# A change to a kernel

A Trainium2 kernel in raw Bass. Each change is traced through the code before it is run; then its result is given, and at the end why.

## The inputs

From the reference program:

~~~python
kernel_name = 'mk_gnn_preln_d4_gnn_r8_2d5fc3'
~~~

The reference program's inputs, by name, type and shape:

~~~text
x: float32 [6250, 64]
src: int32 [200000]
dst: int32 [200000]
edge_attr_32: float32 [200000, 32]
L0_gnn_W1: float32 [64, 64]
L0_gnn_b1: float32 [64]
L0_gnn_W2: float32 [64, 64]
L0_gnn_b2: float32 [64]
L1_gnn_We_k: float32 [64, 1, 64]
L1_gnn_We_b: float32 [1, 64]
L1_gnn_Ws_k: float32 [64, 64]
L1_gnn_Ws_b: float32 [64]
L1_gnn_Wr_k: float32 [64, 1, 64]
L1_gnn_Wr_b: float32 [1, 64]
L1_gnn_Wa_k: float32 [64, 1]
L1_gnn_Wa_b: float32 [1]
L2_gnn_w_self1: float32 [64, 64]
L2_gnn_b_self1: float32 [64]
L2_gnn_w_s2d1: float32 [64, 64]
L2_gnn_b_s2d1: float32 [64]
L2_gnn_w_d2s1: float32 [64, 64]
L2_gnn_b_d2s1: float32 [64]
L2_gnn_w_self2: float32 [64, 64]
L2_gnn_b_self2: float32 [64]
L2_gnn_w_s2d2: float32 [64, 64]
L2_gnn_b_s2d2: float32 [64]
L2_gnn_w_d2s2: float32 [64, 64]
L2_gnn_b_d2s2: float32 [64]
L3_gnn_W1n: float32 [64, 128]
L3_gnn_b1n: float32 [128]
L3_gnn_W2n: float32 [128, 64]
L3_gnn_b2n: float32 [64]
L3_gnn_W1e: float32 [32, 64]
L3_gnn_b1e: float32 [64]
L3_gnn_W2e: float32 [64, 64]
L3_gnn_b2e: float32 [64]
L3_gnn_res_w: float32 [1]
L3_gnn_dp_scale: float32 [1]
L3_gnn_gamma: float32 [64]
L3_gnn_beta: float32 [64]
~~~

## The kernel

This version passes the check below. Parts that the changes do not touch are left out, as marked.

~~~python
from contextlib import ExitStack
import concourse.bass as bass
from concourse import mybir
ALU = mybir.AluOpType
ACT = mybir.ActivationFunctionType
AX_X = mybir.AxisListType.X
F32 = mybir.dt.float32
BF16 = mybir.dt.bfloat16
I32 = mybir.dt.int32
P = 128
N_NODES, D, E_EDGES, DE = 6250, 64, 200000, 32
NT = 49
NP = NT * P
NB = 7
NBLK = NT // NB
BW = NB * P
SPLIT = (4 * P, (NB - 4) * P)
GT = 8
GE = GT * P
G = -(-E_EDGES // GE)
EP = G * GE
T = G * GT
GH = G // 2
SHIFT = 13
# ... lines 25 to 30 stand in the diff
assert G % RB == 0
assert NP >= N_NODES and G % 2 == 0 and GE + NP <= PITCH and LESS > GE
class Steps:
    def __init__(self, eng, sem, base=0, turn=0, per=0):
        self.eng, self.sem, self.base, self.turn, self.per, self.n = eng, sem, base, turn, per, 0
    def did(self, instruction, by=1):
        instruction.then_inc(self.sem, by)
        self.n += by
    def wait(self):
        self.eng.wait_ge(self.sem, self.turn * self.per + self.base + self.n)
    def link(self, instruction):
        self.did(instruction)
        self.wait()
def prefetch_row(dram, row, width):
    return dram.rearrange("(a n) -> a n", a=1)[:, bass.ds(row, width)].to_broadcast([P, width])
def build_program(nc, a, out, dbg):
    top = ExitStack()
    passing = {"scope": ExitStack(), "numbers": []}
    def sem(name, keep=False):
        if keep:
            return top.enter_context(nc.semaphore(name))
        handle = passing["scope"].enter_context(nc.semaphore(name))
        passing["numbers"].append(handle)
        return handle
# ... lines 55 to 61 left out
            numbers = numbers[n:]
        nc.all_engine_barrier()
        passing["scope"].close()
        passing["scope"], passing["numbers"] = ExitStack(), []
    def turns(eng, turn):
        turn(0, True)
        with eng.Fori(1, G // RB) as i:
            turn(i, False)
# ... lines 70 to 75 stand in the diff
    adj_rows = adj_d.rearrange("(d s) o -> d (s o)", s=PITCH)
    send_d = dram("send_d", (NP, 2 * D), F32)
    recv_d = dram("recv_d", (NP, D), F32)
    recvz_d = dram("recvz_d", (EP + NP, D), F32)
    emb_d = dram("emb_d", (G, P, GT * D), F32)
    part_d = dram("part_d", (EP, D), F32)
    gate_d = dram("gate_d", (G, P, GT * D), F32)
    xt_d = dram("xt_d", (NP, D), F32)
    lin_d = dram("lin_d", (EP,), F32)
    wgt_d = dram("wgt_d", (EP,), F32)
    def keep(name, shape, dt):
        return top.enter_context(nc.sbuf_tensor(name, shape, dt))
# ... lines 88 to 92 left out
    src_c = keep("src_c", [P, T], I32)
    dst_c = keep("dst_c", [P, T], F32)
    ident = keep("ident", [P, P], F32)
    identb = keep("identb", [P, P], BF16)
    deg_in = keep("deg_in", [P, NT], F32)
    deg_out = keep("deg_out", [P, NT], F32)
    norm_in = keep("norm_in", [P, NT], F32)
    norm_out = keep("norm_out", [P, NT], F32)
    half_in = keep("half_in", [P, NT], F32)
    half_out = keep("half_out", [P, NT], F32)
# ... lines 103 to 108 stand in the diff
        def sb(name, shape, dt):
            return c.enter_context(nc.sbuf_tensor(name, shape, dt))
        dst_ci = sb("dst_ci", [P, T], I32)
        lin_s = sb("lin_s", [P, T], I32)
        lin_t = sb("lin_t", [P, T], I32)
        key_l = sb("key_l", [P, T], I32)
# ... lines 115 to 123 stand in the diff
                sp.dma_start(lin_s[:], a["src_lin"]).then_inc(ld, 16)
                sp.dma_start(lin_t[:], a["dst_lin"]).then_inc(ld, 16)
# ... lines 126 to 137 stand in the diff
                        sp.dma_start(firsts[0:GH, h, :], ends[:, h, :, 0]).then_inc(st2, 16)
                        sp.dma_start(last_id[0:GH, h, :], ends[:, h, :, P - 1]).then_inc(st2, 16)
                sp.wait_ge(st2, 64)
                sp.wait_ge(ld, 80)
            @block.scalar
            def _(act):
# ... lines 144 to 151 stand in the diff
                pool.wait_ge(ids, 1)
                nc.gpsimd.affine_select(out=ident[:], in_=ident[:], compare_op=ALU.not_equal, fill=1.0, base=0,
                                        pattern=[[-1, P]], channel_multiplier=1).then_inc(ids, 1)
# ... lines 155 to 172 stand in the diff
        key_row = sb("key_row", [P, 2, GE], I32)
        key_c = sb("key_c", [P, T], I32)
        key_ck = sb("key_ck", [P, T], I32)
        dst_k = sb("dst_k", [P, T], I32)
        earlier = sb("earlier", [P, 2 * GE - P], F32)
        junk = sb("junk", [P, GT, GE], BF16)
        tally = sb("tally", [P, 2, GT], F32)
        again = sb("again", [P, 2, GT], I32)
        slot = sb("slot", [P, 2, GT], I32)
        count = sb("count", [P, 2, GT], BF16)
        dump = sb("dump", [P, 2, GT], I32)
        zero_f = sb("zero_f", [P, 8 * GT * D], F32)
        attr = sb("g_attr", [DE + 1, RB, GE], F32)
        w1 = sb("g_w1", [DE + 1, P], F32)
        w2 = sb("g_w2", [P, D], F32)
        b2 = sb("g_b2", [1, GT, D], F32)
        one_r = sb("g_one", [1, P], F32)
        hid = sb("g_hid", [P, 2, GE], F32)
        gates = sb("g_gates", [P, RB, GT * D], F32)
        ps_1 = c.enter_context(nc.psum_tensor("ps_1", [P, 2, 2, 512], F32))
        ps_e = c.enter_context(nc.psum_tensor("ps_e", [P, 2, 512], F32))
        wl, prep, h1, relued, gated, moved = (sem(n) for n in ("g_w", "g_prep", "g_h1", "g_relu", "g_gated", "g_moved"))
        attr_in = [sem(f"g_attr{b}") for b in range(RB)]
        stored = [sem(f"g_st{b}") for b in range(RB)]
# ... lines 197 to 341 stand in the diff
    with ExitStack() as c:
        def sb(name, shape, dt):
            return c.enter_context(nc.sbuf_tensor(name, shape, dt))
        R_IN = 3
        blk = sb("blk", [P, R_IN, NB, BW], BF16)
        blkT = sb("blkT", [P, R_IN, NB, BW], BF16)
        in_part = sb("in_part", [P, NT, NBLK], F32)
        out_part = sb("out_part", [P, NT, NBLK], F32)
        psT = [c.enter_context(nc.psum_tensor(f"psT{j}", [P, BW], BF16)) for j in range(NB)]
        loaded = [sem(f"t_load{q}") for q in range(R_IN)]
        stored = [sem(f"t_store{q}") for q in range(R_IN)]
        turned, moved, summed, degs = sem("t_turned"), sem("t_moved"), sem("t_summed"), sem("t_degs")
# ... lines 354 to 356 left out
        with nc.Block() as block:
# ... lines 358 to 370 left out
            def _(pe):
                def turn(i, first):
                    for C in range(NBLK):
                        pe.wait_ge(loaded[C % R_IN], i * (16 * uses[C % R_IN]) + 16 * (C // R_IN + 1))
                        for j in range(NB):
                            if not (first and C == 0):
                                pe.wait_ge(moved, i * (NBLK * NB) + ((C - 1) * NB + j + 1))
                            for t in range(NB):
                                mm = nc.tensor.transpose(psT[j][:, t * P:(t + 1) * P],
# ... lines 380 to 415 left out
    with ExitStack() as c:
        def sb(name, shape, dt):
            return c.enter_context(nc.sbuf_tensor(name, shape, dt))
# ... lines 419 to 423 left out
        first = sb("first", [P, NT], F32)
# ... lines 425 to 434 left out
        vs, pl, mm_s, rooted = sem("n_dve"), sem("n_pool"), sem("n_pe"), sem("n_root")
        with nc.Block() as block:
            @block.gpsimd
            def _(pool):
                nc.gpsimd.memset(upto[:], 1.0).then_inc(pl, 1)
                nc.gpsimd.iota(spare[:], pattern=[[P, NT]], base=EP, channel_multiplier=1).then_inc(pl, 1)
                pool.wait_ge(pl, 2)
                nc.gpsimd.affine_select(out=upto[:], in_=upto[:], compare_op=ALU.is_ge, fill=0.0, base=0,
                                        pattern=[[1, P]], channel_multiplier=-1).then_inc(pl, 1)
            @block.tensor
            def _(pe):
                pe.wait_ge(pl, 3)
                pe.wait_ge(vs, 1)
                nc.tensor.matmul(ps_in[:], upto[:], deg_in[:], start=True, stop=True)
                nc.tensor.matmul(ps_tot[:], ones[:], deg_in[:], start=True, stop=True).then_inc(mm_s, 1)
            @block.scalar
            def _(act):
                act.wait_ge(vs, 3)
                nc.scalar.sqrt(rt[:], cl[:]).then_inc(rooted, 1)
# ... lines 454 to 512 left out
                def _(act):
                    act.wait_ge(vs, 6)
                    nc.scalar.sqrt(std[:], var[:]).then_inc(rooted, 1)
# ... lines 516 to 535 left out
        sem(n, keep=True) for n in ("s_used", "s_high", "s_low", "s_made", "s_taken", "s_weights", "s_chain"))
    sweeps = [0]
    def sweep(matrix, weight, scale, accumulate):
# ... lines 539 to 543 left out
        with ExitStack() as c:
            ring = c.enter_context(nc.sbuf_tensor(f"ring{n}", [P, RING, NB, BW], BF16))
            high = c.enter_context(nc.sbuf_tensor(f"high{n}", [P, BW], F32))
            low = c.enter_context(nc.sbuf_tensor(f"low{n}", [P, SPLIT[0]], F32))
# ... lines 548 to 633 left out
                def _(sp):
                    for r, name in enumerate(biases):
                        sp.dma_start(rows[:, r, :], row_of(name)).then_inc(ld, 16)
                @block.vector
                def _(dve):
                    dve.wait_ge(ld, 16 * len(biases))
                    work(Steps(dve, vs), rows)
# ... lines 641 to 656 left out
    def node_product(tag, width, fill, local=(), stores=(), hidden=False, prepare=None, extra_bias=None, factor=None):
# ... lines 658 to 660 left out
            def sb(name, shape, dt=F32):
                return c.enter_context(nc.sbuf_tensor(name + tag, shape, dt))
# ... lines 663 to 673 left out
                hid = sb("hid", [P, 2, 512])
# ... lines 675 to 691 left out
                    def turn(i):
                        sp.wait_ge(taken, i + 1)
                        for cols, rows in stores:
                            sp.dma_start(rows[bass.ds(i * BW, BW), :].rearrange("(t p) d -> p t d", p=P),
                                         stage[:, :, cols]).then_inc(stored, 16)
# ... lines 697 to 788 left out
    def dst_rows(g):
        return dstf_d[1:EP + 1].rearrange("(a n) -> a n", a=1)[:, bass.ds(g * GE, GE)].to_broadcast([P, GE])
# ... lines 791 to 794 left out
            def sb(name, shape, dt=F32):
                return c.enter_context(nc.sbuf_tensor(name + tag, shape, dt))
# ... lines 797 to 809 left out
                def _(sp):
                    view = part_d.rearrange("(h g p k) d -> h g p (k d)", h=2, p=P, k=GT)
                    for h in range(2):
                        sp.dma_start(last_row[0:GH, h, :], view[h, :, P - 1, :]).then_inc(ld, 16)
                @block.gpsimd
                def _(pool):
                    nc.gpsimd.iota(iota_i[:], pattern=[[1, P]], base=0, channel_multiplier=0).then_inc(pl, 1)
                    nc.gpsimd.iota(node0_i[:], pattern=[[P, NT]], base=0, channel_multiplier=0).then_inc(pl, 1)
                    for t in range(NT):
                        nc.gpsimd.indirect_dma_start(y_sb[:, t, :], None, part_d,
                                                     bass.IndirectOffsetOnAxis(ap=end_row[:, t:t + 1], axis=0)).then_inc(got, 16)
# ... lines 821 to 892 left out
        for dst, src in ((wcat[0:D, D:2 * D], a["L1_gnn_We_k"].rearrange("f h d -> f (h d)")),
                         (wcat[D:D + 1, D:2 * D], a["L1_gnn_We_b"]),
                         (wcat[0:D, 2 * D:3 * D], a["L1_gnn_Wr_k"].rearrange("f h d -> f (h d)")),
                         (wcat[D:D + 1, 2 * D:3 * D], a["L1_gnn_Wr_b"]),
                         (extra["weT"][:], a["L1_We_T"]),
                         (extra["ws"][:], a["L1_gnn_Ws_k"]),
# ... lines 899 to 929 left out
        def sb(name, shape, dt=F32):
            return c.enter_context(nc.sbuf_tensor(name, shape, dt))
        idx = sb("e_idx", [P, RB, GT], I32)
        sent = sb("sent", [P, RB, GT, 2 * D])
        drow = sb("drow", [P, RB, GE])
        zrow = sb("zrow", [P, RB, GT * D])
        same = sb("same", [P, 2, GT, P])
# ... lines 937 to 944 left out
        rowed = [sem(f"a_row{b}") for b in range(RB)]
        stored = [sem("a_st0"), sem("a_st1")]
        wl, fetched, consts, packed, compared, summed, bent, exped, mids, logged, inverted, chain, dotted, done = (
            sem(f"a_{n}") for n in ("w", "idx", "consts", "packed", "same", "sum", "bent", "exp", "mids", "logged", "inverted",
                                    "chain", "dotted", "done"))
# ... lines 950 to 956 left out
                def turn(i, first):
                    for b in range(RB):
                        if not first:
                            sp.wait_ge(summed, i * RB + (b + 1 - RB))
                        sp.dma_start(drow[:, b, :], dst_rows(i * RB + b)).then_inc(rowed[b], 16)
                        sp.dma_start(zrow[:, b, :], part_rows(recvz_d, i * RB + b)).then_inc(rowed[b], 16)
# ... lines 963 to 1001 left out
                def turn(i, first):
                    for b in range(RB):
                        arguments(i, b, first)
                        if not (first and b < 2):
                            dots(i if b >= 2 else i - 1, (b - 2) % RB, first and b < 4)
# ... lines 1007 to 1035 left out
                def turn(i, first):
                    for b in range(RB):
                        front(i, b, first)
                        back(i, b)
                        if not (first and b < 3):
                            take(i if b >= 3 else i - 1, (b - 3) % RB)
# ... lines 1042 to 1113 left out
        def sb(name, shape, dt=F32):
            return c.enter_context(nc.sbuf_tensor(name, shape, dt))
# ... lines 1116 to 1119 left out
        run, ends_v, segmax, expo = (sb(n, [P, T]) for n in ("run", "ends_v", "segmax", "expo"))
# ... lines 1121 to 1124 left out
        one = sb("one", [1, 1])
        ps_g = c.enter_context(nc.psum_tensor("ps_g", [1, 2, P], F32))
        ps_c1 = c.enter_context(nc.psum_tensor("ps_c1", [P, 1], F32))
        turned, moved, st, ld, vs, pe_row, pe_col, ex, wst, wld, back_t = (
            sem(n) for n in ("m_turned", "m_moved", "m_store", "m_load", "m_dve", "m_row", "m_col", "m_exp", "m_wst", "m_wld",
                             "m_back"))
# ... lines 1131 to 1223 left out
    with ExitStack() as c:
        def sb(name, shape, dt=F32):
            return c.enter_context(nc.sbuf_tensor(name, shape, dt))
        drow = sb("w_drow", [P, RB, GE])
        emb = sb("w_emb", [P, RB, GT * D])
        same = sb("w_same", [P, RB, GT, P])
        part = sb("w_part", [P, RB, GT * D])
        ps_p = c.enter_context(nc.psum_tensor("ps_p", [P, RB, 512], F32))
        loaded = [sem(f"w_load{b}") for b in range(RB)]
        stored = [sem(f"w_st{b}") for b in range(RB)]
        weighed, summed, moved = sem("w_weighed"), sem("w_summed"), sem("w_moved")
# ... lines 1235 to 1290 left out
    def sage_fill(n):
        def fill(sp, wcat, wl, extra):
# ... lines 1293 to 1318 left out
    norm_phase("3", None, False)
    def hidden_fill(sp, wcat, wl, extra):
        sp.dma_start(wcat[0:D, :], a["L3_gnn_W1n"]).then_inc(wl, 16)
        sp.dma_start(wcat[D:D + 1, :], a["L3_gnn_b1n"].rearrange("(a n) -> a n", a=1)).then_inc(wl, 16)
        return 2
    node_product("n3", D, hidden_fill, stores=[(slice(0, D), xt_d)], hidden=True)
    with ExitStack() as c:
        def sb(name, shape, dt=F32):
# ... lines 1327 to 1343 stand in the diff
                def turn(i, first):
                    for b in range(RB):
# ... lines 1346 to 1352 stand in the diff
                turns(sp, turn)
            @block.gpsimd
            def _(pool):
                def turn(i, first):
                    for b in range(RB):
                        pool.wait_ge(fetched, i * RB + (b + 1))
                        pool.nop(nofuse=True)
                        if not first:
                            pool.wait_ge(msgs, i * RB + (b + 1 - RB))
                            pool.nop(nofuse=True)
                        for k in range(GT):
                            nc.gpsimd.indirect_dma_start(
                                xg[:, b, k, :], None, xt_d,
                                bass.IndirectOffsetOnAxis(ap=idx[:, b, k:k + 1], axis=0)).then_inc(gathered[b], 16)
# ... lines 1367 to 1382 stand in the diff
                        if not last:
                            nc.vector.tensor_copy(idx[:, b, :], src_c[:, bass.ds((g + RB) * GT, GT)]).then_inc(fetched, 1)
                        dve.wait_ge(loaded[b], i * 16 + 16)
                        nc.vector.tensor_mul(msg[:, b, :], gates[:, b, :], xg[:, b].rearrange("p k d -> p (k d)")) \
                            .then_inc(msgs, 1)
                turn(0, True)
                with dve.Fori(1, G // RB - 1) as i:
                    turn(i, False)
# ... lines 1391 to 1407 stand in the diff
                    for b in range(RB):
                        act.wait_ge(summed, i * RB + (b + 1))
                        if not first:
                            act.wait_ge(stored[b], i * 16)
                        nc.scalar.copy(part[:, b, :], ps_p[:, b, :]).then_inc(moved, 1)
                        act.wait_ge(moved, i * RB + (b + 1))
                        act.dma_start(part_rows(part_d, i * RB + b), part[:, b, :]).then_inc(stored[b], 16)
                turns(act, turn)
                for b in range(RB):
                    act.wait_ge(stored[b], 16 * (G // RB))
    end_phase()
    with ExitStack() as c:
        rows = c.enter_context(nc.sbuf_tensor("rows3", [P, 2, D], F32))
        res = c.enter_context(nc.sbuf_tensor("res3", [P, 1], F32))
        mean, var, std, rstd = (c.enter_context(nc.sbuf_tensor(n, [P, NT], F32)) for n in ("mean4", "var4", "std4", "rstd4"))
        wl = sem("f_w", keep=True)
        with nc.Block() as block:
            @block.sync
            def _(sp):
                sp.dma_start(rows[:, 0, :], row_of("L3_gnn_gamma")).then_inc(wl, 16)
                sp.dma_start(rows[:, 1, :], row_of("L3_gnn_beta")).then_inc(wl, 16)
                sp.dma_start(res[:], row_of("L3_gnn_res_w", 1)).then_inc(wl, 16)
                sp.wait_ge(wl, 48)
# ... lines 1431 to 1441 left out
        done, vs, rooted = sem("f_done"), sem("f_dve"), sem("f_root")
        full = N_NODES // P
        with nc.Block() as block:
            @block.scalar
            def _(act):
                nc.scalar.sqrt(std[:], var[:]).then_inc(rooted, 1)
# ... lines 1448 to 1458 left out
            def _(sp):
                if out is not None:
                    sp.wait_ge(done, 1)
                    sp.dma_start(out[0:full * P, :].rearrange("(t p) d -> p t d", p=P), x_sb[:, 0:full, :]).then_inc(wl, 16)
                    sp.dma_start(out[full * P:N_NODES, :], x_sb[0:N_NODES - full * P, full, :]).then_inc(wl, 16)
                    sp.wait_ge(wl, 48 + 32)
# ... lines 1465 to 1477 left out
                    n += 16
            sp.wait_ge(s, n)
    if "scope" in dbg:
        dbg["scope"].close()
    top.close()
def layout(inputs):
    import numpy as np
    arrays = {k: np.ascontiguousarray(v) for k, v in inputs.items() if k.startswith("L")}
# ... lines 1486 to 1494 stand in the diff
    attr = np.zeros((DE, EP), np.float32)
    attr[:, :E_EDGES] = np.asarray(inputs["edge_attr_32"]).T
    arrays["attr_T"] = attr
    arrays["L1_We_T"] = np.ascontiguousarray(
        np.concatenate([np.asarray(inputs["L1_gnn_We_k"]).reshape(D, D), np.asarray(inputs["L1_gnn_We_b"])]).T)
    return arrays
def kernel(**inputs):
# ... lines 1502 to 1512 left out
~~~

## The check

Each version is built for the chip and then run in the instruction-level simulator with its race detector on. The run must end, and the outputs must be finite and agree with the reference within bounds. A version can fail by a data race, a semaphore race, a deadlock, NaN or inf, wrong values, a read of memory that it has not written, or a refusal by the build. The simulator fills memory that was never written with NaN and refuses most reads of bytes that still belong to an earlier tile.

## Change 1, to the kernel above

~~~diff
--- before.py
+++ after.py
@@ -25,6 +25,7 @@
 PITCH = 1 << SHIFT
 TAG = 0x40000000
 LESS = 2048.0
+SHORT = 256
 EPS = 1e-5
 BIG = 1e30
 RB = 4
@@ -70,6 +71,7 @@
     def dram(name, shape, dt):
         return nc.dram_tensor(name, shape, dt).ap()
     key_d = dram("key_d", (EP,), I32)
+    dst2_d = dram("dst2_d", (2, EP), BF16)
     dstf_d = dram("dstf_d", (EP + 2,), F32)
     adj_d = dram("adj_d", (NP * PITCH, 1), BF16)
     adjT_d = dram("adjT_d", (NP, NP), BF16)
@@ -103,6 +105,7 @@
     end_row = keep("end_row", [P, NT], I32)
     start_row = keep("start_row", [P, NT], I32)
     own_end = keep("own_end", [P, NT], F32)
+    long_i = keep("long_i", [1, 1], I32)
     first_id = keep("first_id", [P, 2, GT], I32)
     last_id = keep("last_id", [P, 2, GT], F32)
     with ExitStack() as c:
@@ -115,9 +118,19 @@
         key_k = sb("key_k", [P, T], I32)
         dstf_l = sb("dstf_l", [P, T], F32)
         minus1 = sb("minus1", [P, 2], F32)
+        far_i = sb("far_i", [P, T], I32)
+        far = sb("far", [P, T], F32)
+        same_far = sb("same_far", [P, T], F32)
+        any_far = sb("any_far", [P, 1], F32)
+        one_c = sb("one_c", [P, 1], F32)
+        long_f = sb("long_f", [1, 1], F32)
+        ps_long = c.enter_context(nc.psum_tensor("ps_long", [1, 1], F32))
+        dst2_i = sb("dst2_i", [P, 2, T], I32)
+        dst2_l = sb("dst2_l", [P, 2, T], BF16)
         zero_b = sb("zero_b", [P, NP], BF16)
         firsts = sb("firsts", [P, 2, GT], F32)
-        ld, st, zr, vs, ids, st2 = (sem(n) for n in ("p_load", "p_store", "p_zeroed", "p_dve", "p_ident", "p_bounds"))
+        ld, st, zr, vs, ids, st2, fld, fs, fm = (sem(n) for n in (
+            "p_load", "p_store", "p_zeroed", "p_dve", "p_ident", "p_bounds", "p_far_load", "p_far", "p_long"))
         with nc.Block() as block:
             @block.sync
             def _(sp):
@@ -126,12 +139,19 @@
                 sp.dma_start(src_c[:], a["src_col"]).then_inc(ld, 16)
                 sp.dma_start(dst_ci[:], a["dst_col"]).then_inc(ld, 16)
                 sp.dma_start(x_sb[:], a["x"].rearrange("(t p) d -> p t d", p=P)).then_inc(ld, 16)
-                sp.wait_ge(vs, 6)
+                sp.wait_ge(fs, 1)
+                flat = a["dst_lin"].rearrange("p j -> (p j)")
+                sp.dma_start(far_i[0:P - 1, :], flat[SHORT:SHORT + (P - 1) * T].rearrange("(p j) -> p j", j=T)).then_inc(fld, 16)
+                sp.dma_start(far_i[P - 1:P, 0:T - SHORT],
+                             flat[SHORT + (P - 1) * T:EP].rearrange("(a j) -> a j", a=1)).then_inc(fld, 16)
+                sp.wait_ge(vs, 9)
+                for r in range(2):
+                    sp.dma_start(dst2_d[r].rearrange("(p j) -> p j", p=P), dst2_l[:, r, :]).then_inc(st, 16)
                 sp.dma_start(key_d.rearrange("(p j) -> p j", p=P), key_l[:]).then_inc(st, 16)
                 sp.dma_start(dstf_d[1:EP + 1].rearrange("(p j) -> p j", p=P), dstf_l[:]).then_inc(st, 16)
                 sp.dma_start(dstf_d[0:1].rearrange("(a j) -> a j", a=1), minus1[0:1, 0:1]).then_inc(st, 16)
                 sp.dma_start(dstf_d[EP + 1:EP + 2].rearrange("(a j) -> a j", a=1), minus1[0:1, 1:2]).then_inc(st, 16)
-                sp.wait_ge(st, 64)
+                sp.wait_ge(st, 96)
                 ends = dstf_d[1:EP + 1].rearrange("(h g k p) -> g h k p", h=2, k=GT, p=P)
                 with nc.allow_non_contiguous_dma(reason="one number of each tile"):
                     for h in range(2):
@@ -144,8 +164,12 @@
                 act.wait_ge(vs, 1)
                 with act.Fori(0, NT) as i:
                     act.dma_start(adj_rows[bass.ds(i * P, P), 0:NP], zero_b[:]).then_inc(zr, 16)
-                act.dma_start(adj_rows[0:1, NP:NP + GE], zero_b[0:1, 0:GE]).then_inc(zr, 16)
+                act.dma_start(adj_rows[0:2, NP:NP + GE], zero_b[0:2, 0:GE]).then_inc(zr, 16)
                 act.wait_ge(zr, 16 * (NT + 1))
+            @block.tensor
+            def _(pe):
+                pe.wait_ge(fs, 5)
+                nc.tensor.matmul(ps_long[:], any_far[:], one_c[:], start=True, stop=True).then_inc(fm, 1)
             @block.gpsimd
             def _(pool):
                 nc.gpsimd.memset(ident[:], 0.0).then_inc(ids, 1)
@@ -155,18 +179,32 @@
             @block.vector
             def _(dve):
                 s = Steps(dve, vs)
+                fars = Steps(dve, fs)
+                fars.did(nc.vector.memset(far_i[:], -1))
+                fars.did(nc.vector.memset(one_c[:], 1.0))
                 s.did(nc.vector.memset(zero_b[:], 0.0))
                 s.did(nc.vector.memset(minus1[:], -1.0))
                 dve.wait_ge(ld, 80)
+                s.did(nc.vector.tensor_scalar(dst2_i[:, 0, :], lin_t[:], -32, None, ALU.bitwise_and))
+                s.did(nc.vector.tensor_scalar(dst2_i[:, 1, :], lin_t[:], 31, None, ALU.bitwise_and))
                 s.link(nc.vector.tensor_scalar(key_k[:], lin_t[:], SHIFT, TAG, ALU.logical_shift_left, ALU.bitwise_or))
                 s.did(nc.vector.tensor_tensor(key_l[:], key_k[:], lin_s[:], ALU.bitwise_or))
+                s.did(nc.vector.tensor_copy(dst2_l[:], dst2_i[:]))
                 s.did(nc.vector.tensor_copy(dstf_l[:], lin_t[:]))
                 s.did(nc.vector.tensor_copy(dst_c[:], dst_ci[:]))
                 dve.wait_ge(ids, 2)
                 s.did(nc.vector.tensor_copy(identb[:], ident[:]))
+                dve.wait_ge(fld, 32)
+                fars.link(nc.vector.tensor_copy(far[:], far_i[:]))
+                fars.link(nc.vector.tensor_tensor(same_far[:], far[:], dstf_l[:], ALU.is_equal))
+                fars.link(nc.vector.tensor_reduce(any_far[:], same_far[:], AX_X, ALU.max))
+                dve.wait_ge(fm, 1)
+                fars.link(nc.vector.tensor_scalar_min(long_f[:], ps_long[:], 1.0))
+                fars.did(nc.vector.tensor_copy(long_i[:], long_f[:]))
                 dve.wait_ge(st2, 64)
                 s.did(nc.vector.tensor_copy(first_id[0:GH], firsts[0:GH]))
     end_phase()
+    long_flag = nc.values_load(long_i[0:1, 0:1], min_val=0, max_val=1)
     with ExitStack() as c:
         def sb(name, shape, dt):
             return c.enter_context(nc.sbuf_tensor(name, shape, dt))
@@ -197,145 +235,163 @@
         ld0, vs0 = sem("b_load0"), sem("b_dve0")
         rows = [sem("b_row0"), sem("b_row1")]
         pool0, zr2 = sem("b_pool0"), sem("b_zeroed")
-        vs1, landed, ready = sem("b_dve"), sem("b_landed", keep=True), sem("b_ready")
-        with nc.Block() as block:
-            @block.sync
-            def _(sp):
-                sp.dma_start(dst_k[:], a["dst_col"]).then_inc(ld0, 16)
-                row = lambda n: a[n].rearrange("(a n) -> a n", a=1)
-                for half in range(2):
-                    sp.dma_start(w1[0:DE, half * D:(half + 1) * D], a["L3_gnn_W1e"]).then_inc(wl, 16)
-                    sp.dma_start(w1[DE:DE + 1, half * D:(half + 1) * D], row("L3_gnn_b1e")).then_inc(wl, 16)
-                    sp.dma_start(w2[half * D:(half + 1) * D, :], a["L3_gnn_W2e"]).then_inc(wl, 16)
-                for k in range(GT):
-                    sp.dma_start(b2[:, k, :], row("L3_gnn_b2e")).then_inc(wl, 16)
-                for b in range(2):
-                    sp.dma_start(key_row[:, b, :], prefetch_row(key_d, b * GE, GE)).then_inc(rows[b], 16)
-                with sp.Fori(1, G // 2) as i:
+        vs1, ready = sem("b_dve"), sem("b_ready")
+        landed = [sem(f"b_landed{half}", keep=True) for half in range(2)]
+        def build(short):
+            def group(i, b):
+                return i + b * GH if short else i * 2 + b
+            def window(k):
+                return (max(0, k * P - SHORT), min(GE, k * P + P + SHORT)) if short else (0, GE)
+            with nc.Block() as block:
+                @block.sync
+                def _(sp):
+                    sp.dma_start(dst_k[:], a["dst_col"]).then_inc(ld0, 16)
+                    row = lambda n: a[n].rearrange("(a n) -> a n", a=1)
+                    for half in range(2):
+                        sp.dma_start(w1[0:DE, half * D:(half + 1) * D], a["L3_gnn_W1e"]).then_inc(wl, 16)
+                        sp.dma_start(w1[DE:DE + 1, half * D:(half + 1) * D], row("L3_gnn_b1e")).then_inc(wl, 16)
+                        sp.dma_start(w2[half * D:(half + 1) * D, :], a["L3_gnn_W2e"]).then_inc(wl, 16)
+                    for k in range(GT):
+                        sp.dma_start(b2[:, k, :], row("L3_gnn_b2e")).then_inc(wl, 16)
                     for b in range(2):
-                        sp.wait_ge(ready, i * 2 + (b - 1))
-                        sp.dma_start(key_row[:, b, :], prefetch_row(key_d, (i * 2 + b) * GE, GE)).then_inc(rows[b], 16)
-                for b in range(2):
-                    sp.wait_ge(rows[b], 16 * (G // 2))
-            @block.scalar
-            def _(act):
-                act.wait_ge(vs0, 4)
-                zrows = (EP + NP) // P
-                zv = recvz_d.rearrange("(p r) d -> p (r d)", p=P)
-                step = 8 * GT
-                n = 0
-                for r in range(0, zrows, step):
-                    w = min(step, zrows - r)
-                    act.dma_start(zv[:, r * D:(r + w) * D], zero_f[:, 0:w * D]).then_inc(zr2, 16)
-                    n += 1
-                def attributes(g, b):
-                    act.dma_start(attr[0:DE, b, :], a["attr_T"][:, bass.ds(g * GE, GE)]).then_inc(attr_in[b], 16)
-                def turn(i, first, last=False):
+                        sp.dma_start(key_row[:, b, :], prefetch_row(key_d, group(0, b) * GE, GE)).then_inc(rows[b], 16)
+                    with sp.Fori(1, G // 2) as i:
+                        for b in range(2):
+                            sp.wait_ge(ready, i * 2 + (b - 1))
+                            sp.dma_start(key_row[:, b, :], prefetch_row(key_d, group(i, b) * GE, GE)).then_inc(rows[b], 16)
+                    for b in range(2):
+                        sp.wait_ge(rows[b], 16 * (G // 2))
+                @block.scalar
+                def _(act):
+                    act.wait_ge(vs0, 4)
+                    zrows = (EP + NP) // P
+                    zv = recvz_d.rearrange("(p r) d -> p (r d)", p=P)
+                    step = 8 * GT
+                    n = 0
+                    for r in range(0, zrows, step):
+                        w = min(step, zrows - r)
+                        act.dma_start(zv[:, r * D:(r + w) * D], zero_f[:, 0:w * D]).then_inc(zr2, 16)
+                        n += 1
+                    def attributes(g, b):
+                        act.dma_start(attr[0:DE, b, :], a["attr_T"][:, bass.ds(g * GE, GE)]).then_inc(attr_in[b], 16)
+                    def turn(i, first, last=False):
+                        for b in range(RB):
+                            g = i * RB + b
+                            act.wait_ge(h1, i * RB + (b + 1))
+                            if not last:
+                                attributes(g + RB, b)
+                            if not (first and b < 2):
+                                act.wait_ge(gated, i * RB + (b - 1))
+                            nc.scalar.activation(hid[:, b % 2, :], ps_1[:, b % 2].rearrange("p a n -> p (a n)"), ACT.Relu) \
+                                .then_inc(relued, 1)
+                            act.wait_ge(gated, i * RB + (b + 1))
+                            if not first:
+                                act.wait_ge(stored[b], i * 16)
+                            nc.scalar.copy(gates[:, b, :], ps_e[:, b % 2, :]).then_inc(moved, 1)
+                            act.wait_ge(moved, i * RB + (b + 1))
+                            act.dma_start(gate_d[bass.ds(g, 1)].rearrange("a p f -> p (a f)"), gates[:, b, :]).then_inc(stored[b], 16)
                     for b in range(RB):
-                        g = i * RB + b
-                        act.wait_ge(h1, i * RB + (b + 1))
-                        if not last:
-                            attributes(g + RB, b)
-                        if not (first and b < 2):
-                            act.wait_ge(gated, i * RB + (b - 1))
-                        nc.scalar.activation(hid[:, b % 2, :], ps_1[:, b % 2].rearrange("p a n -> p (a n)"), ACT.Relu) \
-                            .then_inc(relued, 1)
-                        act.wait_ge(gated, i * RB + (b + 1))
-                        if not first:
-                            act.wait_ge(stored[b], i * 16)
-                        nc.scalar.copy(gates[:, b, :], ps_e[:, b % 2, :]).then_inc(moved, 1)
-                        act.wait_ge(moved, i * RB + (b + 1))
-                        act.dma_start(gate_d[bass.ds(g, 1)].rearrange("a p f -> p (a f)"), gates[:, b, :]).then_inc(stored[b], 16)
-                for b in range(RB):
-                    attributes(b, b)
-                turn(0, True)
-                with act.Fori(1, G // RB - 1) as i:
-                    turn(i, False)
-                turn(G // RB - 1, False, True)
-                for b in range(RB):
-                    act.wait_ge(stored[b], 16 * (G // RB))
-                act.wait_ge(zr2, 16 * n)
-            @block.tensor
-            def _(pe):
-                pe.wait_ge(prep, 4)
-                def turn(i, first):
+                        attributes(b, b)
+                    turn(0, True)
+                    with act.Fori(1, G // RB - 1) as i:
+                        turn(i, False)
+                    turn(G // RB - 1, False, True)
                     for b in range(RB):
-                        pe.wait_ge(attr_in[b], i * 16 + 16)
-                        if not (first and b < 2):
-                            pe.wait_ge(relued, i * RB + (b - 1))
-                        for half in range(2):
-                            mm = nc.tensor.matmul(ps_1[:, b % 2, half, :], w1[:], attr[:, b, half * 512:(half + 1) * 512],
-                                                  start=True, stop=True)
-                        mm.then_inc(h1, 1)
-                        pe.wait_ge(relued, i * RB + (b + 1))
-                        if not (first and b < 2):
-                            pe.wait_ge(moved, i * RB + (b - 1))
-                        nc.tensor.matmul(ps_e[:, b % 2, :], one_r[:], b2[:].rearrange("a k d -> a (k d)"), start=True, stop=False)
-                        for k in range(GT):
-                            mm = nc.tensor.matmul(ps_e[:, b % 2, k * D:(k + 1) * D], hid[:, b % 2, k * P:(k + 1) * P], w2[:],
-                                                  start=False, stop=k == GT - 1)
-                        mm.then_inc(gated, 1)
-                turns(pe, turn)
-            @block.vector
-            def _(dve):
-                s = Steps(dve, vs0)
-                dve.wait_ge(ld0, 16)
-                s.link(nc.vector.tensor_scalar(key_ck[:], dst_k[:], SHIFT, TAG, ALU.logical_shift_left, ALU.bitwise_or))
-                s.did(nc.vector.tensor_tensor(key_c[:], key_ck[:], src_c[:], ALU.bitwise_or))
-                s.did(nc.vector.memset(earlier[:], 1.0))
-                s.link(nc.vector.memset(zero_f[:], 0.0))
-                nc.vector.memset(attr[DE:DE + 1], 1.0).then_inc(prep, 1)
-                nc.vector.memset(one_r[:], 1.0).then_inc(prep, 1)
-                dve.wait_ge(wl, 16 * (6 + GT))
-                nc.vector.tensor_scalar_mul(w1[:, D:P], w1[:, D:P], -1.0).then_inc(prep, 1)
-                nc.vector.tensor_scalar_mul(w2[D:P, :], w2[D:P, :], -0.1).then_inc(prep, 1)
-                dve.wait_ge(pool0, 2)
-                def turn(i, first):
-                    t = Steps(dve, vs1, turn=i, per=5 * 2)
-                    for b in range(2):
-                        dve.wait_ge(rows[b], i * 16 + 16)
-                        for k in range(GT):
-                            col = bass.ds((i * 2 + b) * GT + k, 1)
-                            w = earlier[:, GE - P - k * P:2 * GE - P - k * P]
-                            last = nc.vector.scalar_tensor_tensor(
-                                out=junk[:, k, :], in0=key_row[:, b, :].bitcast(F32), scalar=key_c[:, col].bitcast(F32),
-                                in1=w, op0=ALU.is_equal, op1=ALU.mult, accum_out=tally[:, b, k:k + 1])
-                        t.link(last)
-                        t.did(nc.vector.tensor_scalar(again[:, b, :], tally[:, b, :], LESS, None, ALU.is_ge))
-                        if not first:
-                            dve.wait_ge(landed, (i * 2 + (b - 1)) * 16 * GT)
-                        t.did(nc.vector.tensor_copy(count[:, b, :], tally[:, b, :]))
-                        t.link(nc.vector.tensor_scalar(slot[:, b, :], key_c[:, bass.ds((i * 2 + b) * GT, GT)], TAG - 1, None,
-                                                       ALU.bitwise_and))
-                        dve.nop(nofuse=True)
-                        t.did(nc.vector.copy_predicated(slot[:, b, :], again[:, b, :], dump[:, b, :]))
-                        t.wait()
-                        dve.sem_inc(ready, 1)
-                turn(0, True)
-                with dve.Fori(1, G // 2) as i:
-                    turn(i, False)
-            @block.gpsimd
-            def _(pool):
-                pool.wait_ge(vs0, 3)
-                nc.gpsimd.affine_select(out=earlier[:], in_=earlier[:], compare_op=ALU.is_ge, fill=1.0 + LESS,
-                                        base=-(GE - P), pattern=[[1, 2 * GE - P]],
-                                        channel_multiplier=-1).then_inc(pool0, 1)
-                nc.gpsimd.iota(dump[:], pattern=[[0, 2], [P, GT]], base=NP, channel_multiplier=1).then_inc(pool0, 1)
-                def turn(i, first):
-                    for b in range(2):
-                        pool.wait_ge(ready, i * 2 + (b + 1))
-                        pool.nop(nofuse=True)
-                        if not (first and b == 0):
-                            pool.wait_ge(landed, (i * 2 + b) * 16 * GT)
+                        act.wait_ge(stored[b], 16 * (G // RB))
+                    act.wait_ge(zr2, 16 * n)
+                @block.tensor
+                def _(pe):
+                    pe.wait_ge(prep, 4)
+                    def turn(i, first):
+                        for b in range(RB):
+                            pe.wait_ge(attr_in[b], i * 16 + 16)
+                            if not (first and b < 2):
+                                pe.wait_ge(relued, i * RB + (b - 1))
+                            for half in range(2):
+                                mm = nc.tensor.matmul(ps_1[:, b % 2, half, :], w1[:], attr[:, b, half * 512:(half + 1) * 512],
+                                                      start=True, stop=True)
+                            mm.then_inc(h1, 1)
+                            pe.wait_ge(relued, i * RB + (b + 1))
+                            if not (first and b < 2):
+                                pe.wait_ge(moved, i * RB + (b - 1))
+                            nc.tensor.matmul(ps_e[:, b % 2, :], one_r[:], b2[:].rearrange("a k d -> a (k d)"), start=True, stop=False)
+                            for k in range(GT):
+                                mm = nc.tensor.matmul(ps_e[:, b % 2, k * D:(k + 1) * D], hid[:, b % 2, k * P:(k + 1) * P], w2[:],
+                                                      start=False, stop=k == GT - 1)
+                            mm.then_inc(gated, 1)
+                    turns(pe, turn)
+                @block.vector
+                def _(dve):
+                    s = Steps(dve, vs0)
+                    dve.wait_ge(ld0, 16)
+                    s.link(nc.vector.tensor_scalar(key_ck[:], dst_k[:], SHIFT, TAG, ALU.logical_shift_left, ALU.bitwise_or))
+                    s.did(nc.vector.tensor_tensor(key_c[:], key_ck[:], src_c[:], ALU.bitwise_or))
+                    s.did(nc.vector.memset(earlier[:], 1.0))
+                    s.link(nc.vector.memset(zero_f[:], 0.0))
+                    nc.vector.memset(attr[DE:DE + 1], 1.0).then_inc(prep, 1)
+                    nc.vector.memset(one_r[:], 1.0).then_inc(prep, 1)
+                    dve.wait_ge(wl, 16 * (6 + GT))
+                    nc.vector.tensor_scalar_mul(w1[:, D:P], w1[:, D:P], -1.0).then_inc(prep, 1)
+                    nc.vector.tensor_scalar_mul(w2[D:P, :], w2[D:P, :], -0.1).then_inc(prep, 1)
+                    dve.wait_ge(pool0, 2)
+                    def turn(i, first):
+                        t = Steps(dve, vs1, turn=i, per=5 * 2)
+                        for b in range(2):
+                            dve.wait_ge(rows[b], i * 16 + 16)
+                            for k in range(GT):
+                                lo, hi = window(k)
+                                col = bass.ds(group(i, b) * GT + k, 1)
+                                w = earlier[:, GE - P - k * P + lo:GE - P - k * P + hi]
+                                last = nc.vector.scalar_tensor_tensor(
+                                    out=junk[:, k, lo:hi], in0=key_row[:, b, lo:hi].bitcast(F32), scalar=key_c[:, col].bitcast(F32),
+                                    in1=w, op0=ALU.is_equal, op1=ALU.mult, accum_out=tally[:, b, k:k + 1])
+                            t.link(last)
+                            t.did(nc.vector.tensor_scalar(again[:, b, :], tally[:, b, :], LESS, None, ALU.is_ge))
+                            if not first:
+                                if short:
+                                    dve.wait_ge(landed[b], i * (16 * GT))
+                                else:
+                                    dve.wait_ge(landed[0], (i * 2 + (b - 1)) * 16 * GT)
+                            t.did(nc.vector.tensor_copy(count[:, b, :], tally[:, b, :]))
+                            t.link(nc.vector.tensor_scalar(slot[:, b, :], key_c[:, bass.ds(group(i, b) * GT, GT)], TAG - 1, None,
+                                                           ALU.bitwise_and))
+                            dve.nop(nofuse=True)
+                            t.did(nc.vector.copy_predicated(slot[:, b, :], again[:, b, :], dump[:, b, :]))
+                            t.wait()
+                            dve.sem_inc(ready, 1)
+                    turn(0, True)
+                    with dve.Fori(1, G // 2) as i:
+                        turn(i, False)
+                @block.gpsimd
+                def _(pool):
+                    pool.wait_ge(vs0, 3)
+                    nc.gpsimd.affine_select(out=earlier[:], in_=earlier[:], compare_op=ALU.is_ge, fill=1.0 + LESS,
+                                            base=-(GE - P), pattern=[[1, 2 * GE - P]],
+                                            channel_multiplier=-1).then_inc(pool0, 1)
+                    nc.gpsimd.iota(dump[:], pattern=[[PITCH, 2], [P, GT]], base=NP, channel_multiplier=1).then_inc(pool0, 1)
+                    def turn(i, first):
+                        for b in range(2):
+                            pool.wait_ge(ready, i * 2 + (b + 1))
                             pool.nop(nofuse=True)
-                        for k in range(GT):
-                            nc.gpsimd.indirect_dma_start(
-                                adj_d, bass.IndirectOffsetOnAxis(ap=slot[:, b, k:k + 1], axis=0),
-                                count[:, b, k:k + 1], None, compute_op=ALU.add).then_inc(landed, 16)
-                turn(0, True)
-                with pool.Fori(1, G // 2) as i:
-                    turn(i, False)
-                pool.wait_ge(landed, 16 * GT * G)
+                            if short and not first:
+                                pool.wait_ge(landed[b], i * (16 * GT))
+                                pool.nop(nofuse=True)
+                            elif not short and not (first and b == 0):
+                                pool.wait_ge(landed[0], (i * 2 + b) * 16 * GT)
+                                pool.nop(nofuse=True)
+                            for k in range(GT):
+                                nc.gpsimd.indirect_dma_start(
+                                    adj_d, bass.IndirectOffsetOnAxis(ap=slot[:, b, k:k + 1], axis=0),
+                                    count[:, b, k:k + 1], None, compute_op=ALU.add).then_inc(landed[b if short else 0], 16)
+                    turn(0, True)
+                    with pool.Fori(1, G // 2) as i:
+                        turn(i, False)
+                    for half in range(2 if short else 1):
+                        pool.wait_ge(landed[half], 16 * GT * (GH if short else G))
+        with nc.If(long_flag > 0):
+            build(False)
+        with nc.Else():
+            build(True)
     if dbg and dbg["stop"] == "build":
         return finish_debug(nc, top, sem, dbg, {"adj": adj_rows[:, 0:NP]})
     end_phase()
@@ -1327,17 +1383,20 @@
             return c.enter_context(nc.sbuf_tensor(name, shape, dt))
         idx = sb("x_idx", [P, RB, GT], I32)
         xg = sb("x_rows", [P, RB, GT, D])
-        drow = sb("x_drow", [P, RB, GE])
+        dst2 = sb("x_dst2", [2, RB, GE], BF16)
+        ones2 = sb("x_ones2", [2, P], BF16)
         gates = sb("x_gates", [P, RB, GT * D])
         same = sb("x_same", [P, RB, GT, P])
         msg = sb("x_msg", [P, RB, GT * D])
         part = sb("x_part", [P, RB, GT * D])
+        ps_d = c.enter_context(nc.psum_tensor("ps_d3", [P, 2, 2, 512], F32))
         ps_p = c.enter_context(nc.psum_tensor("ps_p3", [P, RB, 512], F32))
         gathered = [sem(f"x_gat{b}", keep=True) for b in range(RB)]
         rowed = [sem(f"x_row{b}") for b in range(RB)]
         loaded = [sem(f"x_load{b}") for b in range(RB)]
         stored = [sem(f"x_st{b}") for b in range(RB)]
-        fetched, compared, msgs, summed, moved = (sem(n) for n in ("x_idx_s", "x_same_s", "x_msgs", "x_sum", "x_moved"))
+        const, spread, fetched, compared, msgs, summed, moved = (
+            sem(n) for n in ("x_const", "x_spread", "x_idx_s", "x_same_s", "x_msgs", "x_sum", "x_moved"))
         with nc.Block() as block:
             @block.sync
             def _(sp):
@@ -1346,7 +1405,7 @@
                         g = i * RB + b
                         if not first:
                             sp.wait_ge(compared, i * RB + (b + 1 - RB))
-                        sp.dma_start(drow[:, b, :], dst_rows(g)).then_inc(rowed[b], 16)
+                        sp.dma_start(dst2[:, b, :], dst2_d[:, bass.ds(g * GE, GE)]).then_inc(rowed[b], 16)
                         if not first:
                             sp.wait_ge(msgs, i * RB + (b + 1 - RB))
                         sp.dma_start(gates[:, b, :], gate_d[bass.ds(g, 1)].rearrange("a p f -> p (a f)")).then_inc(loaded[b], 16)
@@ -1367,16 +1426,17 @@
                 turns(pool, turn)
             @block.vector
             def _(dve):
+                nc.vector.memset(ones2[:], 1.0).then_inc(const, 1)
                 for b in range(RB):
                     nc.vector.tensor_copy(idx[:, b, :], src_c[:, b * GT:(b + 1) * GT]).then_inc(fetched, 1)
                 def turn(i, first, last=False):
                     for b in range(RB):
                         g = i * RB + b
-                        dve.wait_ge(rowed[b], i * 16 + 16)
+                        dve.wait_ge(spread, i * RB + (b + 1))
                         if not first:
                             dve.wait_ge(summed, i * RB + (b + 1 - RB))
                         nc.vector.tensor_tensor(
-                            same[:, b], drow[:, b, :].rearrange("p (k e) -> p k e", k=GT),
+                            same[:, b], ps_d[:, b % 2].rearrange("p h (k e) -> p (h k) e", e=P),
                             dst_c[:, bass.ds(g * GT, GT)].unsqueeze(2).to_broadcast([P, GT, P]),
                             ALU.is_equal).then_inc(compared, 1)
                         dve.wait_ge(gathered[b], i * (16 * GT) + 16 * GT)
@@ -1391,17 +1451,31 @@
                 turn(G // RB - 1, False, True)
             @block.tensor
             def _(pe):
+                pe.wait_ge(const, 1)
+                def spread_dst(i, b, first):
+                    pe.wait_ge(rowed[b], i * 16 + 16)
+                    if not (first and b < 2):
+                        pe.wait_ge(compared, i * RB + (b - 1))
+                    for half in range(2):
+                        mm = nc.tensor.matmul(ps_d[:, b % 2, half, :], ones2[:], dst2[:, b, half * 512:(half + 1) * 512],
+                                              start=True, stop=True)
+                    mm.then_inc(spread, 1)
+                def sums(i, b, first):
+                    pe.wait_ge(msgs, i * RB + (b + 1))
+                    pe.wait_ge(compared, i * RB + (b + 1))
+                    if not first:
+                        pe.wait_ge(moved, i * RB + (b + 1 - RB))
+                    for k in range(GT):
+                        mm = nc.tensor.matmul(ps_p[:, b, k * D:(k + 1) * D], same[:, b, k, :], msg[:, b, k * D:(k + 1) * D],
+                                              start=True, stop=True)
+                    mm.then_inc(summed, 1)
                 def turn(i, first):
                     for b in range(RB):
-                        pe.wait_ge(msgs, i * RB + (b + 1))
-                        pe.wait_ge(compared, i * RB + (b + 1))
-                        if not first:
-                            pe.wait_ge(moved, i * RB + (b + 1 - RB))
-                        for k in range(GT):
-                            mm = nc.tensor.matmul(ps_p[:, b, k * D:(k + 1) * D], same[:, b, k, :], msg[:, b, k * D:(k + 1) * D],
-                                                  start=True, stop=True)
-                        mm.then_inc(summed, 1)
+                        spread_dst(i, b, first)
+                        if not (first and b == 0):
+                            sums(i if b else i - 1, (b - 1) % RB, first)
                 turns(pe, turn)
+                sums(G // RB - 1, RB - 1, False)
             @block.scalar
             def _(act):
                 def turn(i, first):
@@ -1486,9 +1560,11 @@
     x = np.zeros((NP, D), np.float32)
     x[:N_NODES] = inputs["x"]
     arrays["x"] = x
-    pad = np.arange(EP - E_EDGES, dtype=np.int32) % (NP - N_NODES) + N_NODES
+    order = np.arange(EP - E_EDGES, dtype=np.int32)
+    pad = order % (NP - N_NODES) + N_NODES
+    pad_dst = order * (NP - N_NODES) // (EP - E_EDGES) + N_NODES
     src = np.concatenate([np.asarray(inputs["src"]), pad])
-    dst = np.concatenate([np.asarray(inputs["dst"]), np.full(EP - E_EDGES, NP - 1, np.int32)])
+    dst = np.concatenate([np.asarray(inputs["dst"]), pad_dst])
     for name, v in (("src", src), ("dst", dst)):
         arrays[f"{name}_lin"] = v.reshape(P, T)
         arrays[f"{name}_col"] = np.ascontiguousarray(v.reshape(T, P).T)
~~~

### Trace

1. Hunks, in order.
   - Constant `SHORT = 256`; DRAM `dst2_d` (2, EP) BF16; kept `long_i` [1,1].
   - Prep phase: `far_i`, `far`, `same_far`, `any_far`, `one_c`, `long_f`, `ps_long`, `dst2_i`, `dst2_l`; semaphores `fld`, `fs`, `fm`. SP waits become `vs` 9 and `st` 96. Two rows are zeroed at column NP. One matmul is added.
   - `long_flag` is loaded from `long_i`.
   - Build phase: `landed` becomes a list of two. `build(short)` uses `group`, `window` and a two-row `dump`, under `nc.If`/`nc.Else`.
   - Layer 3: `drow` is replaced by `dst2`, `ones2` and `ps_d` (4 banks), with semaphores `const` and `spread`. PE is skewed by one group.
   - Layout: pad destinations are spread.

2. Sizes. G = 196, EP = 200704, T = 1568, GH = 98. The added prep SBUF is three tiles of 6272 B, plus 12544 and 6272, about 37.6 KB. The printed tiles there (six of 6272, `zero_b` 12544, `x_sb` about 12.5 KB, `src_c` and `dst_c`) stay well below 208 KiB. Some kept tiles are unprinted.

3. Prep counts on `vs`: zero_b 1, minus1 2, dst2_i 3 and 4, key_k 5 (linked), key_l 6, dst2_l 7, dstf_l 8, dst_c 9, identb 10. SP's `wait_ge(vs, 9)` covers every store source. `dst2_l` reads `dst2_i` after the link at 5. SP stores are 2 + 4 = 6, which is 96. ACT keeps NT + 1 zeroing DMAs.

4. Does the shifted load stay in bounds? The first part takes 256 to 199392 for 127 partitions, and the rest is 1312 = T - 256 elements. The final 256 slots of partition 127 keep -1 from the memset, and SP waits `fs` 1 before writing over it. Every byte of `far_i` is written, in order.

5. `same_far` reads `dstf_l` with no wait on `vs` 8. Is that a same-engine race? Between them stands `fars.link` on the `far` copy, a later DVE instruction whose completion is waited for. The PSUM page of the Trainium skill calls VectorE's queue strict FIFO, and a warning elsewhere says a semaphore or an intervening DVE op removes the stale read. Here both `dst_c`/`identb`/`far` ops and the link intervene. The checked `t.link(last)` uses one completion for eight tally writes as well. No fault found.

6. `fs`: 1 far_i, 2 one_c, 3 far, 4 same_far, 5 any_far. PE waits 5 and multiplies [P,1] by [P,1] into [1,1]; `fm` 1; then `long_f` 6 (linked) and `long_i` 7. A cycle? SP needs only `fs` 1 before `fld`, and needs `vs` 9 before the stores, and DVE reaches 9 without `fld`. DVE waits `st2` last. No cycle. `long_i` is loaded after `end_phase` and its barrier.

7. Flag meaning. A hit means dst[s] = dst[s+256], so a sorted run exceeds 256. The old pad was one run of 704 and would always set it. The new `pad_dst` is order*22//704 + 6250, 32 edges per node up to 6271, still sorted. Pad degrees change only for nodes 6250 and above. How omitted phases treat them is not printed, though outputs stop at N_NODES.

8. Window. Tile k, partition p is position 128k+p; equal keys lie within 255, inside [128k-256, 128k+384). For k=0, lo=0, hi=384, `earlier[:, 896:1280]`. For k=7, lo=640, hi=1024, `earlier[:, 640:1024]`. Both match the old offset plus lo. `junk` is never read. Equal counts and the LESS mark are preserved.

9. Can the two halves add to one cell at once? In short mode group i+98b runs on `landed[b]`. In flight together are group i with 98+i or 97+i. A key run of at most 256 touches only adjacent groups, so the only cross-half pair is 97 and 98. Group 98 is i=0, b=1; pool waits `landed[1]` ≥ 128 at i=1, b=1, long before group 97. So that pair is ordered. Within a half, `landed[b]` ≥ 128i orders consecutive groups.

10. Dump cells. Half 0 uses row 0 columns 6272 to 7295, half 1 the same columns of row 1, through the PITCH step. Both rows are zeroed by `adj_rows[0:2, NP:NP + GE]`. Within one group P*k+p is unique. That is closed by the iota pattern `[[PITCH, 2], [P, GT]]`.

11. Reuse of `count` and `slot`: DVE waits `landed[b]` ≥ 128i before rewriting either. First turn needs none. Final waits: 128*98 on both. `t` steps are 5 per b, 10 per turn, as `per` says. Key row prefetch in turn 1, b=0 waits `ready` 1, and b=1 waits 2. The long branch keeps the old numbers on `landed[0]`.

12. Layer 3 values. 6271 splits into 6240 and 31. 6240 = 195*32 fits bf16's 8 significant bits, and 31 too. The K=2 matmul with ones sums exactly in fp32, so `is_equal` with `dst_c` holds. Negative immediate -32 on int32 `bitwise_and` depends on the builder's encoding; raw bits in bit-vector mode give the intended mask.

13. Layer 3 banks. `ps_d` takes 4 banks, `ps_p` 4, total 8, each `ps_d` matmul 512 fp32 in one bank. The DVE reads two banks in one operand, with `(h k)` stride 128 throughout; only one input is PSUM.

14. Waits. spread(0,0), spread(0,1), sums(0,0), spread(0,2) with `compared` ≥ 1, and so on. spread(i,0) waits 4i-1, which is (i-1, b=2), the last user of slot 0. spread(i,1) waits 4i, which is b=3. PE and DVE never share a `ps_d` bank. sums(i-1,3) waits `moved` ≥ 4(i-1), the older use of bank 3; at i=1 this is 0. The final sums(48,3) waits `msgs` 196, `moved` 192.

15. Deadlock? DVE (0,1) needs `spread` 2, issued before sums(0,0). DVE (1,0) needs `spread` 5 and `summed` 1; PE reaches spread(1,0) after sums(0,2), needing `msgs` 3 only. SP's `dst2` refill waits `compared`, which follows PE's read. The chain moves.

16. Every added access found an ordering. The riskiest is the two halves' concurrent accumulates into `adj_d`. It is closed by `pool.wait_ge(landed[b], i * (16 * GT))` with the flag and separate dump rows. Residual risk lies in builder handling of `nc.If`/`nc.Else` around blocks and in unprinted pad-node code. The forecast is that the version passes.

Verdict before the run: it passes the check (chance of passing: 79 in 100).

### Result

The version passed the check.

## Why change 1 passed

A near version failed with a data race:

~~~text
RaceCondition: Single-core race (core 0)
READ(adj_d) without proper synchronization with prior op WRITE(adj_d) that updates b_landed1 to 704, but this READ only waited on b_landed1 >= 640. Both are SDMA packets (numbered per (queue, engine) ring, over the whole run, in the order their producers registered them): prior is packet #91 on SWDGE queue 0 (qPoolDynamic) engine 0; current is packet #99 on SWDGE queue 0 (qPoolDynamic) engine 0: same ring (engine 0), but no packet from #91 up to (not including) #99 carries DMB, and a bit on the later packet itself orders nothing before it. Remedy: DMB on the earlier packet (or one between them [cut]
[cut]
~~~

From that version to this one:

~~~diff
--- before.py
+++ after.py
@@ -165,5 +165,5 @@
                 with act.Fori(0, NT) as i:
                     act.dma_start(adj_rows[bass.ds(i * P, P), 0:NP], zero_b[:]).then_inc(zr, 16)
-                act.dma_start(adj_rows[0:1, NP:NP + GE], zero_b[0:1, 0:GE]).then_inc(zr, 16)
+                act.dma_start(adj_rows[0:2, NP:NP + GE], zero_b[0:2, 0:GE]).then_inc(zr, 16)
                 act.wait_ge(zr, 16 * (NT + 1))
             @block.tensor
@@ -369,5 +369,5 @@
                                             base=-(GE - P), pattern=[[1, 2 * GE - P]],
                                             channel_multiplier=-1).then_inc(pool0, 1)
-                    nc.gpsimd.iota(dump[:], pattern=[[0, 2], [P, GT]], base=NP, channel_multiplier=1).then_inc(pool0, 1)
+                    nc.gpsimd.iota(dump[:], pattern=[[PITCH, 2], [P, GT]], base=NP, channel_multiplier=1).then_inc(pool0, 1)
                     def turn(i, first):
                         for b in range(2):
~~~

The easiest place to break is the short build. It keeps one group of each half in flight, and both halves accumulate into `adj_d`. The pool waits only for its own half: `pool.wait_ge(landed[b], i * (16 * GT))`.

Real cells stay apart. With no run above 256, halves share a destination only across groups 97 and 98, and group 98 has landed long before 97 is issued.

Dump cells stay apart only through `pattern=[[PITCH, 2], [P, GT]]`, which puts half 1 one row lower. The near version had `[[0, 2], [P, GT]]`, so tile k of both halves named the same dump cells.

Its message fits. An add that brings `b_landed1` to 704 = 5·128 + 4·16 is i=5, b=1, k=3. The later access had waited only for 640. Packet #99 is eight after #91, so it is likely i=6, b=0, k=3, which waits on `landed[0]`. The message does not name that instruction. It says that the shared ring orders nothing here, because no packet from #91 up to #99 carries DMB. The Trainium skill's DMA rule on accumulates is to wait for the earlier DMA's semaphore.

`adj_rows[0:2, NP:NP + GE]` belongs to the same fix: it initialises the new dump row before the adds read it. Without it the adds would read unwritten cells (not run). The long build alone would need neither change, since it waits for every previous group on `landed[0]`. As printed it shares the iota, so it too uses the second dump row.

On a chip. No chip run of this version is shown, and a pass in the simulator leaves that open.

The trace in hindsight. The forecast was right. Step 10, with step 9, decided it: separate dump rows, and real cells meeting only at groups 97 and 98.

One false step. Step 15 says PE reaches spread(1,0) after sums(0,2), "needing msgs 3 only". sums(0,2) also waits `compared` ≥ 3, and spread(1,0) waits `rowed[0]` ≥ 32 and `compared` ≥ 3. The chain still moves, because DVE makes `compared` 3 before `msgs` 3 and the refill of slot 0 needs `compared` ≥ 1.

The pass settles, for the build and simulator, the -32 immediate of step 12 and the `nc.If`/`nc.Else` doubt of step 16. Step 2 (kept tiles) and step 7 (pad nodes) rested partly on left-out lines. The near version ran the short branch: its message names `b_landed1`, which only the short build increments. The two lines that differ do not touch the flag.

To carry over. When a change lets two streams of accumulating DMAs run with separate semaphores, check that every destination of one, the dump cells for masked entries included, is disjoint from the other's in-flight destinations, and that any newly separated cells are initialised.
